# KAN feed-forward, causal attention, gated scan and expert-choice MoE for 16 sequences

A Trainium2 kernel in Tile, and a series of changes to it. Each change is traced through the code, then its result is given.

The first phase runs KAN, attention, KAN and a final layer norm per batch as Python generators, interleaved by `step` and `turn()`. `tc.manual_schedule` holds PE, Activation, DVE and Pool to the order in which the code emits their instructions. For each `b` a loop of 44 passes steps `weights(b)` and `maxima(b + 1)` and then every generator in `sides`, among them `stage_in(b + 2)` from i = 0, `outputs` from i = 11, 22 and 33, and `stage_out(b - 1)` from i = 13. Tiles come from pools with few slots, and the PSUM pools together fill eight banks. Later phases pick tokens per expert, run the expert MLPs, a scan layer and a second round of experts.

## The inputs

The reference program's inputs, by name, type and shape:

~~~text
L0_attn_x: float32 [16, 512, 128]
L0_attn_Wq: float32 [128, 128]
L0_attn_Wk: float32 [128, 32]
L0_attn_Wv: float32 [128, 32]
L0_attn_Wo: float32 [128, 128]
L0_ffn_Win: float32 [128, 64]
L0_ffn_bin_: float32 [64]
L0_ffn_W1: float32 [64, 16]
L0_ffn_b1: float32 [64, 16]
L0_ffn_W2: float32 [64, 16]
L0_ffn_b2: float32 [64]
L0_ffn_Wout: float32 [64, 128]
L0_ffn_bout: float32 [128]
L1_attn_W_toP: float32 [128, 64]
L1_attn_W_U: float32 [128, 64, 4]
L1_attn_W_F: float32 [128, 64]
L1_attn_W_V: float32 [64, 4]
L1_attn_W_lam: float32 [64, 64]
L1_attn_B_mat: float32 [64, 64]
L1_attn_C_mat: float32 [64, 64]
L1_attn_W_fromP: float32 [64, 128]
L1_ffn_gate_w: float32 [8, 128]
L1_ffn_w1: float32 [8, 128, 512]
L1_ffn_w2: float32 [8, 512, 128]
~~~

## The kernel

This version passes the check below.

~~~python
from contextlib import ExitStack
import concourse.bass as bass
import concourse.tile as tile
from concourse import mybir
from concourse.masks import make_causal_mask, make_identity
from concourse._compat import with_exitstack
F32 = mybir.dt.float32
U32 = mybir.dt.uint32
BF16 = mybir.dt.bfloat16
AF = mybir.ActivationFunctionType
ALU = mybir.AluOpType
AX = mybir.AxisListType
P = 128
S = 512
NT = S // P
D = 128
M = 64
HALF = 8
HD = 8
NR = 4
NG = 4
NH = NR * NG
NQP = 10
MXR = 96
E = 8
F = 512
NF = F // P
CAP = 128
EPS = 1e-5
NEG = -1.0e30
@with_exitstack
def tile_macaron(
    ctx: ExitStack,
    tc: tile.TileContext,
    x_in, wq_in, wk_in, wv_in, wo_in,
    win_in, bin_in, kw1_in, kb1_in, kw2_in, kb2_in, wout_in, bout_in,
    wtop_in, wu_in, wf_in, wvv_in, wlam_in, bmat_in, cmat_in, wfrom_in,
    gate_in, mw1_in, mw2_in,
    rope_in, rows_in,
    out,
):
    nc = tc.nc
    B = x_in.shape[0]
    PSUM = bass.MemoryType.PSUM
    const = ctx.enter_context(tc.tile_pool(name="const", bufs=1))
    x = []
    for b in range(B):
        xt = const.tile([P, NT, D], F32, name=f"x{b}")
        nc.sync.dma_start(out=xt, in_=x_in[b].rearrange("(c p) d -> p c d", p=P))
        x.append(xt)
    xnd = [tc.dram_tile([S, D], F32, name=f"xnd{b}") for b in range(B)]
    ident = const.tile([P, P], F32, name="ident")
    make_identity(nc, ident)
    mhalf = const.tile([P, NT], F32, name="mhalf")
    nc.gpsimd.memset(mhalf, -0.5)
    gate_sb = const.tile([E, D], F32, name="gate_sb")
    nc.scalar.dma_start(out=gate_sb, in_=gate_in)
    gateT = const.tile([D, E], F32, name="gateT")
    scores = const.tile([P, NT, B, E], F32, name="scores")
    probs = const.tile([P, NT, B * E], F32, name="probs")
    tokT = const.tile([CAP, B * E], F32, name="tokT")
    tokI = const.tile([CAP, B * E], U32, name="tokI")
    gainT = const.tile([CAP, B * E], F32, name="gainT")
    def layernorm(small, xt, dst):
        st = small.tile([P, NT, 6], F32, name="ln_st")
        mv = small.tile([P, NT, 2], F32, name="ln_mv")
        for c in range(NT):
            nc.vector.bn_stats(out=st[:, c, :], in_=xt[:, c, :])
        for c in range(NT):
            nc.vector.bn_aggr(out=mv[:, c, :], in_=st[:, c, :])
        ve = small.tile([P, NT], F32, name="ln_ve")
        nc.vector.tensor_scalar_add(ve, mv[:, :, 1], EPS)
        rstd = small.tile([P, NT], F32, name="ln_rstd")
        nc.gpsimd.tensor_tensor(rstd, ve, mhalf, ALU.pow)
        for c in range(NT):
            nc.vector.tensor_scalar(
                dst[:, c, :], xt[:, c, :], mv[:, c, 0:1], rstd[:, c : c + 1],
                ALU.subtract, ALU.mult,
            )
    def transposed(psum, tag, src, dst, copy):
        ps = psum.tile([P, NT, P], F32, name="ps_t", tag=tag)
        for c in range(NT):
            nc.tensor.transpose(ps[:, c, :], src[:, c, :], ident)
        copy(dst, ps.rearrange("p c q -> p (c q)"))
    def gate_scores(psum, tag, xnT, b):
        ps = psum.tile([P, NT, E], F32, name="ps_g", tag=tag)
        for c in range(NT):
            nc.tensor.matmul(ps[:, c, :], lhsT=xnT[:, bass.ts(c, P)], rhs=gateT, start=True, stop=True)
        nc.vector.tensor_copy(scores[:, :, b, :], ps)
    with ExitStack() as ph:
        cst = ph.enter_context(tc.tile_pool(name="p1_const", bufs=1))
        small = ph.enter_context(tc.tile_pool(name="p1_small", bufs=4))
        w2p = ph.enter_context(tc.tile_pool(name="p1_w2", bufs=2))
        w1p = ph.enter_context(tc.tile_pool(name="p1_w1", bufs=1))
        vap = ph.enter_context(tc.tile_pool(name="p1_va", bufs=3))
        hp = ph.enter_context(tc.tile_pool(name="p1_h", bufs=4))
        ptp = ph.enter_context(tc.tile_pool(name="p1_pt", bufs=2))
        mm = ph.enter_context(tc.tile_pool(name="p1_mm", bufs=2, space=PSUM))
        avp = ph.enter_context(tc.tile_pool(name="p1_av", bufs=1, space=PSUM))
        kap = ph.enter_context(tc.tile_pool(name="p1_ka", bufs=1, space=PSUM))
        scp = ph.enter_context(tc.tile_pool(name="p1_sc", bufs=2, space=PSUM))
        stp = ph.enter_context(tc.tile_pool(name="p1_st", bufs=2, space=PSUM))
        win = cst.tile([D, 2, M], F32, name="win")
        binc = cst.tile([P, 1], F32, name="binc")
        kw1 = cst.tile([P, HALF], F32, name="kw1")
        kb1 = cst.tile([P, HALF], F32, name="kb1")
        kw2 = cst.tile([P, HALF], F32, name="kw2")
        for a in range(2):
            rows = slice(a * M, (a + 1) * M)
            cols = slice(a * HALF, (a + 1) * HALF)
            nc.scalar.dma_start(out=win[:, a, :], in_=win_in)
            nc.scalar.dma_start(out=binc[rows, :], in_=bin_in.unsqueeze(1))
            nc.scalar.dma_start(out=kw1[rows, :], in_=kw1_in[:, cols])
            nc.scalar.dma_start(out=kb1[rows, :], in_=kb1_in[:, cols])
            nc.scalar.dma_start(out=kw2[rows, :], in_=kw2_in[:, cols])
        kb2 = cst.tile([M, 1], F32, name="kb2")
        nc.scalar.dma_start(out=kb2, in_=kb2_in.unsqueeze(1))
        wout = cst.tile([P, D], F32, name="wout")
        for a in range(2):
            nc.scalar.dma_start(out=wout[a * M : (a + 1) * M, :], in_=wout_in)
        bout = cst.tile([1, D], F32, name="bout")
        nc.scalar.dma_start(out=bout, in_=bout_in.unsqueeze(0))
        rbias = cst.tile([P, HALF], F32, name="rbias")
        nc.vector.scalar_tensor_tensor(rbias, in0=kw1, scalar=binc, in1=kb1, op0=ALU.mult, op1=ALU.add)
        w2w = cst.tile([P, HALF, D], F32, name="w2w")
        for u in range(HALF):
            nc.vector.tensor_scalar(w2w[:, u, :], wout, kw2[:, u : u + 1], 0.5, ALU.mult, ALU.mult)
        ones = cst.tile([1, P], F32, name="ones1")
        nc.gpsimd.memset(ones, 1.0)
        kcr = cst.tile([1, D], F32, name="kcr")
        kcst = cst.tile([P, NT, D], F32, name="kcst")
        KR = NR * HD
        wq = cst.tile([D, NH, HD], F32, name="wq")
        nc.scalar.dma_start(out=wq, in_=wq_in.rearrange("k (h d) -> k h d", d=HD))
        wk = cst.tile([D, 2, NR, HD], F32, name="wk")
        nc.scalar.dma_start(out=wk[:, 0, :, :], in_=wk_in.rearrange("k (h d) -> k h d", d=HD))
        wv = cst.tile([D, KR], F32, name="wv")
        nc.scalar.dma_start(out=wv, in_=wv_in)
        wo = cst.tile([D, D], F32, name="wo")
        nc.scalar.dma_start(out=wo, in_=wo_in)
        rope = cst.tile([P, 2, S], F32, name="rope")
        nc.scalar.dma_start(out=rope, in_=rope_in)
        hh = HD // 2
        wqr = cst.tile([D, NH, HD], F32, name="wqr")
        nc.vector.tensor_copy(wqr[:, :, 0:hh], wq[:, :, hh:HD])
        nc.vector.tensor_copy(wqr[:, :, hh:HD], wq[:, :, 0:hh])
        nc.vector.tensor_copy(wk[:, 1, :, 0:hh], wk[:, 0, :, hh:HD])
        nc.vector.tensor_copy(wk[:, 1, :, hh:HD], wk[:, 0, :, 0:hh])
        identb = cst.tile([P, P], BF16, name="identb")
        make_identity(nc, identb)
        causal = cst.tile([P, P], BF16, name="causal")
        make_causal_mask(nc, causal, NEG)
        QP, KP = [], []
        for i in range(NQP):
            t = cst.tile([P, NG, S], BF16, name=f"qp{i}")
            nc.gpsimd.memset(t[MXR - 32 : MXR, :, :], 0.0)
            QP.append(t)
        for i in range(3):
            t = cst.tile([P, NR, S], BF16, name=f"kp{i}")
            nc.vector.memset(t[MXR - 32 : MXR, :, :], 0.0)
            nc.vector.memset(t[MXR : MXR + 3, :, :], 1.0)
            KP.append(t)
        ROWS = slice(0, MXR + 3)
        def packed(b):
            return [QP[(NR * b + r) % NQP] for r in range(NR)], KP[b % 3]
        psg = mm.tile([D, E], F32, name="ps_gate", tag="mm")
        nc.tensor.transpose(psg, gate_sb, ident[0:E, 0:E])
        nc.vector.tensor_copy(gateT, psg)
        psc = mm.tile([1, D], F32, name="ps_kc", tag="mm")
        nc.tensor.matmul(psc, lhsT=kb2, rhs=wout[0:M, :], start=True, stop=True)
        nc.vector.tensor_add(kcr, psc, bout)
        psc = mm.tile([P, D], F32, name="ps_kc2", tag="mm")
        nc.tensor.matmul(psc, lhsT=ones, rhs=kcr, start=True, stop=True)
        for c in range(NT):
            nc.vector.tensor_scalar_mul(kcst[:, c, :], psc, 0.5)
        def norm(xt):
            st = small.tile([P, NT, 6], F32, name="ln_st")
            mv = small.tile([P, NT, 2], F32, name="ln_mv")
            for c in range(NT):
                nc.vector.bn_stats(out=st[:, c, :], in_=xt[:, c, :])
            yield
            for c in range(NT):
                nc.vector.bn_aggr(out=mv[:, c, :], in_=st[:, c, :])
            rstd = small.tile([P, NT], F32, name="ln_rstd")
            nc.vector.tensor_scalar_add(rstd, mv[:, :, 1], EPS)
            nc.gpsimd.tensor_tensor(rstd, rstd, mhalf, ALU.pow)
            yield
            yield
            xl = w2p.tile([P, NT, D], F32, name="kan_x")
            for c in range(NT):
                nc.vector.tensor_scalar(xl[:, c, :], xt[:, c, :], mv[:, c, 0:1], rstd[:, c : c + 1],
                                        ALU.subtract, ALU.mult)
            yield
            yield
            xT = yield from turned(xl, "kan_xT", w2p)
            return xl, xT
        def turned(src, name, pool):
            ps = mm.tile([P, NT, P], F32, name="ps_t", tag="mm")
            for c in range(NT):
                nc.tensor.transpose(ps[:, c, :], src[:, c, :], ident)
            yield
            dst = pool.tile([P, S], F32, name=name)
            nc.scalar.copy(dst, ps.rearrange("p c q -> p (c q)"))
            yield
            return dst
        def kan(b):
            _, xT = yield from norm(x[b])
            nc.gpsimd.tensor_tensor(x[b], x[b], kcst, ALU.add)
            ps = mm.tile([P, S], F32, name="ps_s", tag="mm")
            nc.tensor.matmul(ps, lhsT=win.rearrange("d a m -> d (a m)"), rhs=xT, start=True, stop=True)
            yield
            sk = w2p.tile([P, S], F32, name="kan_s")
            nc.scalar.copy(sk, ps)
            yield
            po = kap.tile([P, NT, D], F32, name="ps_ko")
            for u in range(HALF):
                h = hp.tile([P, S], F32, name="kan_h")
                nc.scalar.activation(h, sk, AF.Relu, bias=rbias[:, u : u + 1], scale=kw1[:, u : u + 1])
                yield
                for c in range(NT):
                    nc.tensor.matmul(po[:, c, :], lhsT=h[:, bass.ts(c, P)], rhs=w2w[:, u, :],
                                     start=(u == 0 and c == 0), stop=(u == HALF - 1), skip_group_check=True)
                yield
            nc.vector.tensor_add(x[b], po, x[b])
            yield
        def parts(src, r, dst, copies):
            copies(dst[:, 0, :], src)
            yield
            nc.gpsimd.tensor_tensor(r, src, dst[:, 0, :], ALU.subtract)
            yield
            copies(dst[:, 1, :], r)
            yield
            nc.gpsimd.tensor_tensor(dst[:, 2, :], r, dst[:, 1, :], ALU.subtract)
            yield
        def pack(to, scr, rows, first):
            for i in range(3):
                for j in range(3):
                    w = scr[i if first else j][rows]
                    k = (i * 3 + j) * HD
                    nc.sync.dma_start(out=to[k : k + HD, :, :], in_=w.rearrange("(h d) t -> d h t", d=HD))
        def attn_in(b, st):
            _, xT = yield from norm(x[b])
            pk = mm.tile([2 * KR, S], F32, name="ps_pk", tag="mm")
            nc.tensor.matmul(pk, lhsT=wk.rearrange("k w h d -> k (w h d)"), rhs=xT, start=True, stop=True)
            yield
            ka = w1p.tile([KR, S], F32, name="rope_ka")
            nc.vector.tensor_mul(ka, pk[0:KR, :], rope[0:KR, 0, :])
            kb = w1p.tile([KR, S], F32, name="rope_kb")
            nc.vector.tensor_mul(kb, pk[KR : 2 * KR, :], rope[KR : 2 * KR, 1, :])
            pa = mm.tile([P, S], F32, name="ps_pa", tag="mm")
            nc.tensor.matmul(pa, lhsT=wq.rearrange("k h d -> k (h d)"), rhs=xT, start=True, stop=True)
            yield
            k = w1p.tile([KR, S], F32, name="k")
            nc.gpsimd.tensor_tensor(k, ka, kb, ALU.add)
            ta = w1p.tile([P, S], F32, name="rope_a")
            nc.vector.tensor_mul(ta, pa, rope[:, 0, :])
            pb = mm.tile([P, S], F32, name="ps_pb", tag="mm")
            nc.tensor.matmul(pb, lhsT=wqr.rearrange("k h d -> k (h d)"), rhs=xT, start=True, stop=True)
            yield
            tb = w1p.tile([P, S], F32, name="rope_b")
            nc.vector.tensor_mul(tb, pb, rope[:, 1, :])
            pv = mm.tile([P, NT, KR], F32, name="ps_v", tag="mm")
            for c in range(NT):
                nc.tensor.matmul(pv[:, c, :], lhsT=xT[:, bass.ts(c, P)], rhs=wv, start=True, stop=True)
            yield
            q = w1p.tile([P, S], F32, name="q")
            nc.gpsimd.tensor_tensor(q, ta, tb, ALU.add)
            kpart = w1p.tile([KR, 3, S], BF16, name="kpart")
            kp_steps = parts(k, ka, kpart, nc.gpsimd.tensor_copy)
            step(kp_steps)
            va = vap.tile([P, NT, NR, 32], F32, name="va")
            nc.gpsimd.memset(va[:, :, :, HD:32], 0.0)
            nc.gpsimd.memset(va[:, :, :, HD : HD + 1], 1.0)
            nc.vector.tensor_copy(va[:, :, :, 0:HD], pv.rearrange("p c (r d) -> p c r d", d=HD))
            st["va"] = va
            yield
            qpart = w1p.tile([P, 3, S], BF16, name="qpart")
            qp_steps = parts(q, ta, qpart, nc.scalar.copy)
            while step(qp_steps):
                step(kp_steps)
                yield
            run(kp_steps)
            qp, kp = packed(b)
            scr = tc.dram_tile([3, KR, S], BF16, name=f"ks{b}")
            nc.sync.dma_start(out=scr.rearrange("i p t -> p i t"), in_=kpart)
            pack(kp, scr, slice(0, KR), False)
            scr = tc.dram_tile([3, P, S], BF16, name=f"qs{b}")
            nc.sync.dma_start(out=scr.rearrange("i p t -> p i t"), in_=qpart)
            for r in range(NR):
                while taken[0] < NR * b + r - NQP + 1:
                    yield
                pack(qp[r], scr, slice(32 * r, 32 * r + 32), True)
            yield
        def stage_in(b, st):
            yield from kan(b)
            yield from attn_in(b, st)
        BANKS = [(3, (0,)), (3, (1,)), (3, (2,)), (3, (3,)), (2, (0,)), (2, (1,)), (2, (2,)), (2, (3,)),
                 (1, (0, 1)), (1, (2, 3)), (0, (0, 1, 2, 3))]
        def in_bank(ps, gs):
            return ps.rearrange("p (u w) -> p u w", w=S // len(gs))
        def maxima(b, st):
            qp, kp = packed(b)
            for half in range(2):
                mneg = w2p.tile([P, NT, NH // 2], F32, name="mneg")
                for r in (2 * half, 2 * half + 1):
                    for c, gs in BANKS:
                        n = (c + 1) * P
                        v = in_bank(scp.tile([P, S], F32, name="ps_sc"), gs)
                        nc.tensor.matmul(v[:, :, n - P : n], lhsT=identb,
                                         rhs=causal.unsqueeze(1).to_broadcast([P, len(gs), P]),
                                         start=True, stop=False, skip_group_check=True)
                        for u, g in enumerate(gs):
                            nc.tensor.matmul(v[:, u, 0:n], lhsT=qp[r][0 : 9 * HD, g, bass.ts(c, P)],
                                             rhs=kp[0 : 9 * HD, r, 0:n],
                                             start=False, stop=(u == len(gs) - 1), skip_group_check=True)
                        h = (r % 2) * NG + gs[0]
                        nc.vector.tensor_reduce(mneg[:, c, h : h + len(gs)], v[:, :, 0:n], AX.X, ALU.max, negate=True)
                        yield
                max_rows(b, half, mneg)
        def max_rows(b, half, mneg):
            H2 = NH // 2
            ms = w2p.tile([P, NT, 3, H2], BF16, name="ms")
            r = w2p.tile([P, NT, H2], F32, name="ms_r")
            nc.vector.tensor_copy(ms[:, :, 0, :], mneg)
            nc.vector.tensor_sub(r, mneg, ms[:, :, 0, :])
            nc.vector.tensor_copy(ms[:, :, 1, :], r)
            nc.vector.tensor_sub(ms[:, :, 2, :], r, ms[:, :, 1, :])
            pm = mm.tile([3 * H2, NT, P], BF16, name="ps_m", tag="mm")
            for c in range(NT):
                nc.tensor.transpose(pm[:, c, :], ms[:, c, :, :].rearrange("p i h -> p (i h)"), identb)
            mr = w2p.tile([3 * H2, S], BF16, name="mr")
            nc.vector.tensor_copy(mr, pm.rearrange("p c q -> p (c q)"))
            scr = tc.dram_tile([3, H2, S], BF16, name=f"ms{b}_{half}")
            nc.sync.dma_start(out=scr.rearrange("i h t -> (i h) t"), in_=mr)
            for k in range(2):
                nc.sync.dma_start(out=packed(b)[0][2 * half + k][MXR : MXR + 3, :, :],
                                  in_=scr[:, k * NG : (k + 1) * NG, :])
        OFF = [0, 512, 896, 1152]
        def weights(b, st):
            qp, kp = packed(b)
            st["pt"] = {}
            for r in range(NR):
                pt = ptp.tile([P, NG, 1280], F32, name="pt")
                st["pt"][r] = pt
                for c, gs in BANKS:
                    c = NT - 1 - c
                    n = S - c * P
                    v = in_bank(stp.tile([P, S], F32, name="ps_st"), gs)
                    for u, g in enumerate(gs):
                        nc.tensor.matmul(v[:, u, 0:n], lhsT=kp[ROWS, r, bass.ts(c, P)],
                                         rhs=qp[r][ROWS, g, c * P : S], start=True, stop=True)
                    o = pt[:, gs[0] : gs[0] + len(gs), OFF[c] : OFF[c] + n]
                    nc.scalar.activation(o, v[:, :, 0:n], AF.Exp, scale=HD ** -0.5)
                    dg = o[:, :, 0:P]
                    nc.gpsimd.affine_select(out=dg, in_=dg, compare_op=ALU.is_ge, fill=0.0, base=0,
                                            pattern=[[0, len(gs)], [1, P]], channel_multiplier=-1)
                    if c == NT - 1:
                        taken[0] = NR * b + r + 1
                    yield
        def outputs(b, st, r):
            pt, va, y = st["pt"].pop(r), st["va"], st["y"]
            yield
            yield
            po = avp.tile([P, S], F32, name="ps_av")
            for c in range(NT):
                n = S - c * P
                for g in range(NG):
                    nc.tensor.matmul(po[32 * g : 32 * g + 32, c * P : S], lhsT=va[:, c, r, :],
                                     rhs=pt[:, g, OFF[c] : OFF[c] + n], start=(c == 0), stop=(c == NT - 1))
                yield
            oT = w2p.tile([P, NT, P], F32, name="oT")
            nc.scalar.copy(oT.rearrange("p c q -> p (c q)"), po)
            yield
            pq = mm.tile([P, NT, NG, 32], F32, name="ps_oq", tag="mm")
            for c in range(NT):
                nc.tensor.transpose(pq[:, c, :, :].rearrange("p r w -> p (r w)"), oT[:, c, :], ident)
            yield
            rd = small.tile([P, NT, NG, 1], F32, name="rden")
            nc.vector.reciprocal(rd, pq[:, :, :, HD : HD + 1])
            nc.vector.tensor_mul(y[:, :, r, :, :], pq[:, :, :, 0:HD], rd.to_broadcast([P, NT, NG, HD]))
            yield
        def stage_out(b, st):
            yT = yield from turned(st["y"].rearrange("p c r g d -> p c (r g d)"), "yT", w1p)
            po = mm.tile([P, NT, D], F32, name="ps_o", tag="mm")
            for c in range(NT):
                nc.tensor.matmul(po[:, c, :], lhsT=yT[:, bass.ts(c, P)], rhs=wo, start=True, stop=True)
            yield
            nc.vector.tensor_add(x[b], po, x[b])
            yield
            yield from kan(b)
            xn, xT = yield from norm(x[b])
            nc.sync.dma_start(out=xnd[b].rearrange("(c p) d -> p c d", p=P), in_=xn)
            ps = mm.tile([P, NT, E], F32, name="ps_g", tag="mm")
            for c in range(NT):
                nc.tensor.matmul(ps[:, c, :], lhsT=xT[:, bass.ts(c, P)], rhs=gateT, start=True, stop=True)
            yield
            nc.vector.tensor_copy(scores[:, :, b, :], ps)
            yield
        def step(g):
            return g is not None and next(g, g) is not g
        def run(g):
            while step(g):
                pass
        ph.enter_context(tc.manual_schedule(engines={
            mybir.EngineType.PE, mybir.EngineType.Activation, mybir.EngineType.DVE, mybir.EngineType.Pool}))
        taken = [0]
        sts = [dict() for _ in range(B)]
        run(stage_in(0, sts[0]))
        run(maxima(0, sts[0]))
        run(stage_in(1, sts[1]))
        sides = []
        def turn():
            sides[:] = [g for g in sides if step(g)]
        for b in range(B):
            sts[b]["y"] = w2p.tile([P, NT, NR, NG, HD], F32, name="y")
            wts = weights(b, sts[b])
            mxs = maxima(b + 1, sts[b + 1]) if b + 1 < B else None
            if b + 2 < B:
                sides.append(stage_in(b + 2, sts[b + 2]))
                into = sides[-1]
            for i in range(NR * len(BANKS)):
                step(wts)
                step(mxs)
                if i % len(BANKS) == 0 and i:
                    sides.append(outputs(b, sts[b], i // len(BANKS) - 1))
                if i == 13 and b > 0:
                    sides.append(stage_out(b - 1, sts[b - 1]))
                turn()
            run(mxs)
            sides.append(outputs(b, sts[b], NR - 1))
            while b + 2 < B and into in sides:
                turn()
        while sides:
            turn()
        sides.append(stage_out(B - 1, sts[B - 1]))
        while sides:
            turn()
    wexp = ctx.enter_context(tc.tile_pool(name="wexp", bufs=1))
    mw1 = wexp.tile([D, E, F], F32, name="mw1")
    mw2 = wexp.tile([P, E, NF, D], F32, name="mw2")
    for e in range(E):
        nc.scalar.dma_start(out=mw1[:, e, :], in_=mw1_in[e])
        nc.sync.dma_start(out=mw2[:, e, :, :], in_=mw2_in[e].rearrange("(c p) d -> p c d", p=P))
    def experts(last):
        with ExitStack() as ph:
            cst = ph.enter_context(tc.tile_pool(name="moe_const", bufs=1))
            gp = ph.enter_context(tc.tile_pool(name="moe_g", bufs=3))
            wp = ph.enter_context(tc.tile_pool(name="moe_w", bufs=2))
            hp = ph.enter_context(tc.tile_pool(name="moe_h", bufs=3))
            mm = ph.enter_context(tc.tile_pool(name="moe_mm", bufs=2, space=PSUM))
            php = ph.enter_context(tc.tile_pool(name="moe_ph", bufs=2, space=PSUM))
            pyp = ph.enter_context(tc.tile_pool(name="moe_py", bufs=2, space=PSUM))
            pacc = ph.enter_context(tc.tile_pool(name="moe_acc", bufs=2, space=PSUM))
            iota = cst.tile([P, S], F32, name="iota")
            nc.gpsimd.iota(iota, pattern=[[1, S]], base=0, channel_multiplier=0,
                           allow_small_or_imprecise_dtypes=True)
            mx = cst.tile([P, NT * B], F32, name="mx")
            sc3 = scores.rearrange("p c b e -> p (c b) e")
            pr3 = probs.rearrange("p c (b e) -> p (c b) e", e=E)
            nc.vector.tensor_reduce(mx, sc3, AX.X, ALU.max)
            nc.vector.tensor_sub(pr3, sc3, mx.unsqueeze(2).to_broadcast([P, NT * B, E]))
            nc.scalar.activation(pr3, pr3, AF.Exp)
            sm = cst.tile([P, NT * B], F32, name="sm")
            nc.vector.tensor_reduce(sm, pr3, AX.X, ALU.add)
            rs = cst.tile([P, NT * B], F32, name="rs")
            nc.vector.reciprocal(rs, sm)
            nc.vector.tensor_mul(pr3, pr3, rs.unsqueeze(2).to_broadcast([P, NT * B, E]))
            wk = cst.tile([P, S], F32, name="wk")
            transposed(mm, "mm", probs, wk, nc.vector.tensor_copy)
            gain = cst.tile([P, CAP], F32, name="gain")
            tok = cst.tile([P, CAP], U32, name="tok")
            for i in range(CAP // 8):
                m8 = gain[:, bass.ts(i, 8)]
                nc.vector.max(out=m8, in_=wk)
                nc.vector.max_index(tok[:, bass.ts(i, 8)], m8, wk)
                nc.vector.match_replace(out=wk, in_to_replace=m8, in_values=wk, imm_value=-1.0)
            tokf = cst.tile([P, CAP], F32, name="tokf")
            nc.vector.tensor_copy(tokf, tok)
            ps = mm.tile([P, 2, P], F32, name="ps_r", tag="mm")
            nc.tensor.transpose(ps[:, 0, :], tokf, ident)
            nc.tensor.transpose(ps[:, 1, :], gain, ident)
            nc.vector.tensor_copy(tokT, ps[:, 0, :])
            nc.vector.tensor_copy(tokI, ps[:, 0, :])
            nc.vector.tensor_scalar_mul(gainT, ps[:, 1, :], 0.5)
            def fetch(b):
                xg = gp.tile([CAP, E, D], F32, name="xg")
                for e in range(E):
                    n = b * E + e
                    nc.gpsimd.indirect_dma_start(
                        out=xg[:, e, :], out_offset=None, in_=xnd[b],
                        in_offset=bass.IndirectOffsetOnAxis(ap=tokI[:, n : n + 1], axis=0),
                    )
                return xg
            def dispatch(b, xg):
                xinT = wp.tile([D, E, CAP], F32, name="xinT")
                for half in range(2):
                    copy = nc.vector.tensor_copy if half else nc.scalar.copy
                    sl = slice(half * 4, half * 4 + 4)
                    transposed(mm, "mm", xg[:, sl, :], xinT[:, sl, :].rearrange("d e j -> d (e j)"), copy)
                return xinT
            def mlp(b, xinT):
                acc = pacc.tile([P, NT, D], F32, name="acc")
                hs, ys = {}, {}
                for step in range(E + 2):
                    if step < E:
                        e = step
                        pst = php.tile([P, NF, CAP], F32, name="ps_h")
                        for f in range(NF):
                            nc.tensor.matmul(pst[:, f, :], lhsT=mw1[:, e, bass.ts(f, P)],
                                             rhs=xinT[:, e, :], start=True, stop=True)
                        h = hp.tile([P, NF, CAP], F32, name="h")
                        nc.scalar.activation(h, pst, AF.Gelu)
                        hs[e] = h
                    if 1 <= step <= E:
                        e = step - 1
                        n = b * E + e
                        sel = hp.tile([CAP, S], F32, name="sel")
                        nc.vector.tensor_scalar(sel, iota, tokT[:, n : n + 1], None, ALU.is_equal)
                        h = hs.pop(e)
                        py = pyp.tile([CAP, D], F32, name="ps_y")
                        for f in range(NF):
                            nc.tensor.matmul(py, lhsT=h[:, f, :], rhs=mw2[:, e, f, :],
                                             start=(f == 0), stop=(f == NF - 1))
                        ye = hp.tile([CAP, D], F32, name="ye")
                        nc.vector.tensor_scalar_mul(ye, py, gainT[:, n : n + 1])
                        ys[e] = ye, sel
                    if step >= 2:
                        e = step - 2
                        ye, sel = ys.pop(e)
                        for c in range(NT):
                            nc.tensor.matmul(acc[:, c, :], lhsT=sel[:, bass.ts(c, P)], rhs=ye,
                                             start=(e == 0 and c == 0), stop=(e == E - 1),
                                             skip_group_check=True)
                nc.vector.tensor_add(x[b], acc, x[b])
                if last:
                    nc.sync.dma_start(out=out[b].rearrange("(c p) d -> p c d", p=P), in_=x[b])
            xgs = [fetch(0), fetch(1)]
            ready = dispatch(0, xgs.pop(0))
            for b in range(B):
                now = ready
                if b + 2 < B:
                    xgs.append(fetch(b + 2))
                if b + 1 < B:
                    ready = dispatch(b + 1, xgs.pop(0))
                mlp(b, now)
    experts(last=False)
    with ExitStack() as ph:
        cst = ph.enter_context(tc.tile_pool(name="ssm_const", bufs=1))
        small = ph.enter_context(tc.tile_pool(name="ssm_small", bufs=4))
        wp = ph.enter_context(tc.tile_pool(name="ssm_w", bufs=3))
        mm = ph.enter_context(tc.tile_pool(name="ssm_mm", bufs=8, space=PSUM))
        wu = cst.tile([D, M, 4], F32, name="wu")
        nc.scalar.dma_start(out=wu, in_=wu_in)
        wvb = cst.tile([D, M, 4], F32, name="wvb")
        nc.sync.dma_start(out=wvb.rearrange("p m a -> p (m a)"),
                          in_=wvv_in.rearrange("m a -> (m a)").partition_broadcast(P))
        weff = cst.tile([D, M], F32, name="weff")
        nc.scalar.dma_start(out=weff, in_=wtop_in)
        wf = cst.tile([D, M], F32, name="wf")
        nc.scalar.dma_start(out=wf, in_=wf_in)
        blocks = []
        for name, src in (("wlam", wlam_in), ("bmat", bmat_in), ("cmat", cmat_in)):
            t = cst.tile([P, P], F32, name=name)
            nc.gpsimd.memset(t, 0.0)
            for a in range(2):
                nc.sync.dma_start(out=t[a * M : (a + 1) * M, a * M : (a + 1) * M], in_=src)
            blocks.append(t)
        wlam, bmat, cmat = blocks
        wfrom = cst.tile([P, D], F32, name="wfrom")
        for a in range(2):
            nc.scalar.dma_start(out=wfrom[a * M : (a + 1) * M, :], in_=wfrom_in)
        nc.vector.tensor_mul(wu, wu, wvb)
        ws = cst.tile([D, M], F32, name="ws")
        nc.vector.tensor_reduce(ws, wu, AX.X, ALU.add)
        nc.vector.tensor_add(weff, weff, ws)
        for pair in range(B // 2):
            pt = mm.tile([P, S], F32, name="ps_t2", tag="mm")
            pf = mm.tile([P, S], F32, name="ps_f", tag="mm")
            for a in range(2):
                b = 2 * pair + a
                xl = wp.tile([P, NT, D], F32, name="xl")
                layernorm(small, x[b], xl)
                xT = wp.tile([D, S], F32, name="xT")
                transposed(mm, "mm", xl, xT, nc.scalar.copy)
                rows = slice(a * M, (a + 1) * M)
                nc.tensor.matmul(pt[rows, :], lhsT=weff, rhs=xT, start=True, stop=True)
                nc.tensor.matmul(pf[rows, :], lhsT=wf, rhs=xT, start=True, stop=True)
            t = wp.tile([P, S], F32, name="t")
            nc.vector.tensor_copy(t, pt)
            fg = wp.tile([P, S], F32, name="fg")
            nc.scalar.activation(fg, pf, AF.Sigmoid)
            pl = mm.tile([P, S], F32, name="ps_l", tag="mm")
            nc.tensor.matmul(pl, lhsT=wlam, rhs=fg, start=True, stop=True)
            lam = wp.tile([P, S], F32, name="lam")
            nc.scalar.activation(lam, pl, AF.Sigmoid)
            pu = mm.tile([P, S], F32, name="ps_u", tag="mm")
            nc.tensor.matmul(pu, lhsT=bmat, rhs=t, start=True, stop=True)
            s = wp.tile([P, S], F32, name="s")
            nc.vector.tensor_tensor_scan(s, lam, pu, 0.0, ALU.mult, ALU.add)
            pc = mm.tile([P, S], F32, name="ps_c2", tag="mm")
            nc.tensor.matmul(pc, lhsT=cmat, rhs=s, start=True, stop=True)
            tt = wp.tile([P, S], F32, name="tt")
            nc.vector.tensor_add(tt, pc, t)
            for a in range(2):
                b = 2 * pair + a
                rows = slice(a * M, (a + 1) * M)
                po = mm.tile([P, NT, D], F32, name="ps_h2", tag="mm")
                for c in range(NT):
                    nc.tensor.matmul(po[:, c, :], lhsT=tt[rows, bass.ts(c, P)], rhs=wfrom[rows, :],
                                     start=True, stop=True)
                nc.vector.tensor_add(x[b], po, x[b])
                xn = wp.tile([P, NT, D], F32, name="xl")
                layernorm(small, x[b], xn)
                nc.sync.dma_start(out=xnd[b].rearrange("(c p) d -> p c d", p=P), in_=xn)
                xT = wp.tile([D, S], F32, name="xT")
                transposed(mm, "mm", xn, xT, nc.scalar.copy)
                gate_scores(mm, "mm", xT, b)
    experts(last=True)
_INS = [
    "L0_attn_x", "L0_attn_Wq", "L0_attn_Wk", "L0_attn_Wv", "L0_attn_Wo",
    "L0_ffn_Win", "L0_ffn_bin_", "L0_ffn_W1", "L0_ffn_b1", "L0_ffn_W2", "L0_ffn_b2",
    "L0_ffn_Wout", "L0_ffn_bout",
    "L1_attn_W_toP", "L1_attn_W_U", "L1_attn_W_F", "L1_attn_W_V", "L1_attn_W_lam",
    "L1_attn_B_mat", "L1_attn_C_mat", "L1_attn_W_fromP",
    "L1_ffn_gate_w", "L1_ffn_w1", "L1_ffn_w2",
]
_OUTS = [((16, 512, 128), "float32")]
def _constants():
    import numpy as np
    f = np.float32
    half = HD // 2
    inv = (f(1.0) / np.power(f(10000.0), np.arange(half, dtype=f) / f(half))).astype(f)
    fr = (np.arange(S, dtype=f)[None, :] * inv[:, None]).astype(f)
    cos, sin = np.cos(fr).astype(f), np.sin(fr).astype(f)
    d = np.arange(P) % HD
    rope = np.stack([cos[d % half], np.where((d < half)[:, None], -sin[d % half], sin[d % half])], axis=1)
    w = np.arange(P) % 32
    rows = np.stack(
        [w // 8 == g for g in range(NG)] + [w < 16, w == 16, w >= 16, w == 0], axis=1
    )
    return {"rope": np.ascontiguousarray(rope, dtype=f), "rows": np.ascontiguousarray(rows.astype(f))}
def kernel(**inputs):
    import numpy as _np
    import concourse.bacc as _bacc
    import concourse.tile as _tile
    from concourse import mybir as _mybir
    from concourse.bass_utils import run_bass_kernel_spmd as _run
    nc = _bacc.Bacc("TRN2", target_bir_lowering=False, num_devices=1)
    given = {name: _np.ascontiguousarray(inputs[name]) for name in _INS}
    given.update(_constants())
    arrays, args = {}, []
    for name, a in given.items():
        arrays[f"in_{name}_dram"] = a
        args.append(nc.dram_tensor(f"in_{name}_dram", a.shape, _mybir.dt.from_np(a.dtype), kind="ExternalInput").ap())
    for i, (shape, dtype) in enumerate(_OUTS):
        dt = _mybir.dt.from_np(_np.dtype(dtype))
        args.append(nc.dram_tensor(f"out_{i}_dram", shape, dt, kind="ExternalOutput").ap())
    with _tile.TileContext(nc) as tc:
        tile_macaron(tc, *args)
    r = _run(nc, [arrays], core_ids=[0])
    got = tuple(r.results[0][f"out_{i}_dram"] for i in range(len(_OUTS)))
    return got[0]
~~~

## The check

Each version is built for the chip and then run in the instruction-level simulator with its race detector on. The run must end, and the outputs must be finite and agree with the reference within bounds. A version can fail by a data race (a PSUM bank conflict among them), a semaphore race, a deadlock, NaN or inf, wrong values, a read of memory that it has not written, or a refusal by the build. The simulator fills memory that was never written with NaN and refuses most reads of bytes that still belong to an earlier tile. Tile gives a tile its slot at its first write; tiles of one tag take their slots in the order in which the code first writes them, while other ready work may be reordered; a deadlock over slots is found when the kernel is built.

## Change 1, to the kernel above

~~~diff
--- before.py
+++ after.py
@@ -212,7 +212,7 @@
             sk = w2p.tile([P, S], F32, name="kan_s")
             nc.scalar.copy(sk, ps)
             yield
-            po = kap.tile([P, NT, D], F32, name="ps_ko")
+            po = mm.tile([P, NT, D], F32, name="ps_ko", tag="mm")
             for u in range(HALF):
                 h = hp.tile([P, S], F32, name="kan_h")
                 nc.scalar.activation(h, sk, AF.Relu, bias=rbias[:, u : u + 1], scale=kw1[:, u : u + 1])
~~~

The change takes the accumulator `ps_ko` of `kan` from the two-slot `mm` pool under the tag `mm` in place of its own one-slot pool `kap`. Two things are to be checked: whether no PE instruction waits for an `mm` slot whose release comes later in PE's own order while `ps_ko` stays open across yields, and whether `kan` calls of `stage_in` and `stage_out` that overlap leave `mm` enough slots.

`stage_in(b + 2)` takes one step per pass. Its 11th step (i = 10) holds the first `ps_ko` matmuls, its 26th (i = 25) the `tensor_add` that reads them. Meanwhile other `mm` tiles live, first write to last read: `ps_t` 13–14, `ps_o` 15–16, `ps_oq` 18–19, `ps_m` inside i = 22 before `turn()`, `ps_t` 22–23, `ps_s` 24–25. Each is read before the next is written, so the second slot serves them in turn, and PE waits only for readers already emitted on Activation or DVE.

`stage_out(b - 1)` starts at i = 13. Its `ps_ko` is written in step 15 (i = 27) and read in step 30 (i = 42), so the two accumulators never overlap. Beside it stand `ps_oq` 29–30, `ps_t` 31–32, `ps_pk` 33–34, `ps_pa` 34–35, `ps_pb` 35–36, `ps_v` 36–37 and `ps_oq` 40–41. Where two meet in one pass, the DVE read is emitted before the new matmul.

`start=(u == 0 and c == 0)` clears the whole reused bank's bits, as the Trainium skill's page "PSUM — Partial Sum Buffer" states, so earlier tenants leave nothing to accumulate on.

Verdict: it passes the check.

Result: the version passed the check.

## Change 2, to the kernel above

~~~diff
--- before.py
+++ after.py
@@ -92,7 +92,6 @@
         small = ph.enter_context(tc.tile_pool(name="p1_small", bufs=4))
         w2p = ph.enter_context(tc.tile_pool(name="p1_w2", bufs=2))
         w1p = ph.enter_context(tc.tile_pool(name="p1_w1", bufs=1))
-        vap = ph.enter_context(tc.tile_pool(name="p1_va", bufs=3))
         hp = ph.enter_context(tc.tile_pool(name="p1_h", bufs=4))
         ptp = ph.enter_context(tc.tile_pool(name="p1_pt", bufs=2))
         mm = ph.enter_context(tc.tile_pool(name="p1_mm", bufs=2, space=PSUM))
@@ -268,7 +267,7 @@
             kpart = w1p.tile([KR, 3, S], BF16, name="kpart")
             kp_steps = parts(k, ka, kpart, nc.gpsimd.tensor_copy)
             step(kp_steps)
-            va = vap.tile([P, NT, NR, 32], F32, name="va")
+            va = w2p.tile([P, NT, NR, 32], F32, name="va")
             nc.gpsimd.memset(va[:, :, :, HD:32], 0.0)
             nc.gpsimd.memset(va[:, :, :, HD : HD + 1], 1.0)
             nc.vector.tensor_copy(va[:, :, :, 0:HD], pv.rearrange("p c (r d) -> p c r d", d=HD))
~~~

The change removes the three-slot pool `vap` and allocates `va` from the two-slot pool `w2p`. Two things are to be checked: whether the `va` of batch `b` has had its last read in `outputs` before `stage_in(b + 2)` must write its own, and whether the Pool memsets of `va` wait on nothing that needs an `affine_select` issued later on Pool.

`stage_in(2)` takes one step per pass of the b = 0 loop. `kan` uses 26 steps, `norm` 7 and the projections 4, so `va` is first written in step 38, at i = 37. The two `w2p` slots then hold the `va` of batches 0 and 1. Batch 0's is last read by `outputs(0, 3)`, which is appended only after that loop, so its matmuls stand on PE behind everything up to i = 43.

DVE therefore stops at `nc.vector.tensor_copy(va[:, :, :, 0:HD], ...)`. Its order is fixed, so the `tensor_reduce` calls of `maxima(1)` at i = 38 and 39 wait behind it. Their two `ps_sc` tiles fill `scp`, and PE stops at the i = 40 matmul, which wants a third. PE never reaches `outputs(0, 3)`, so no `va` is released: the circle is closed.

The Pool memsets want the same slot. Behind them on Pool stand the `affine_select` calls of i = 38 to 43, which finish the `pt` of r = 3 that `outputs(0, 3)` reads. That closes a second circle, and the build finds the deadlock.

Verdict: it deadlocks.

Result: the version deadlocked.

~~~text
DeadlockException: Deadlock detected!
Tile va_1426 (needed by I-1429, InstTensorCopy from kernel.py::273) is waiting for a slot of tag 'va' (without tag= or offset=, a tile's tag is its name) of pool 'p1_w2' (bufs=2); all of that tag's slots are held by va_391, va_814.
Tile ps_sc_1465 (needed by I-1466, InstMatmult from kernel.py::308) is waiting for a slot of tag 'ps_sc' (without tag= or offset=, a tile's tag is its name) of pool 'p1_sc' (bufs=2); all of that tag's slots are held by ps_sc_1438, ps_sc_1453.
If the tiles on a line above must be live at the same time, raise bufs= for their tag or give some of them another tag.
  line 657, in kernel: with _tile.TileContext(nc) as tc:
~~~

## Change 3, to the kernel above

~~~diff
--- before.py
+++ after.py
@@ -361,7 +361,7 @@
             pt, va, y = st["pt"].pop(r), st["va"], st["y"]
             yield
             yield
-            po = avp.tile([P, S], F32, name="ps_av")
+            po = mm.tile([P, S], F32, name="ps_av", tag="mm")
             for c in range(NT):
                 n = S - c * P
                 for g in range(NG):
~~~

The change allocates the attention accumulator `ps_av` in `outputs` from the shared two-slot `mm` tag in place of the one-slot pool `avp`. Two things are to be checked: whether every `mm` tile that other generators first write while `ps_av` is open can get a slot without waiting on later work of the same engine, and whether `ps_av` keeps its bank until `oT` is copied.

`outputs` first writes `ps_av` in its third step, finishes its matmuls in the sixth and copies `oT` in the seventh. For r = 0, 1, 2 that spans i = 13–17, 24–28 and 35–39. Beside it live `ps_t` 13–14 and `ps_o` 15–16, then `ps_s` 24–25, then `ps_pb` 35–36 and `ps_v` 36–37: one at a time, so two slots serve.

`outputs(b - 1, 3)` spans i = 2–6, with `sides` ordered `stage_out(b - 2)`, `outputs`, `stage_in(b + 2)`. At i = 6 `ps_g` comes up while `ps_av` and `stage_in`'s `ps_t` hold both slots. PE waits for the copy into `oT`, the next Activation instruction emitted. That copy needs only matmuls of i ≤ 5, ahead of `ps_g` on PE, so the wait ends.

`ps_av` is 512 F32 per partition, one bank, held until its last accessor, the `oT` copy. Each `g` owns one 32-partition quadrant, and its c = 0 matmul covers all 512 columns. The Trainium skill's page "PSUM — Partial Sum Buffer" limits a clear to the written bank and quadrants, so groups in the other `mm` bank leave these sums alone.

Verdict: it passes the check.

Result: the version passed the check.

## Change 4, to the kernel above

~~~diff
--- before.py
+++ after.py
@@ -384,17 +384,16 @@
             po = mm.tile([P, NT, D], F32, name="ps_o", tag="mm")
             for c in range(NT):
                 nc.tensor.matmul(po[:, c, :], lhsT=yT[:, bass.ts(c, P)], rhs=wo, start=True, stop=True)
-            yield
             nc.vector.tensor_add(x[b], po, x[b])
             yield
             yield from kan(b)
-            xn, xT = yield from norm(x[b])
+            xn = w2p.tile([P, NT, D], F32, name="kan_x")
+            layernorm(small, x[b], xn)
             nc.sync.dma_start(out=xnd[b].rearrange("(c p) d -> p c d", p=P), in_=xn)
-            ps = mm.tile([P, NT, E], F32, name="ps_g", tag="mm")
-            for c in range(NT):
-                nc.tensor.matmul(ps[:, c, :], lhsT=xT[:, bass.ts(c, P)], rhs=gateT, start=True, stop=True)
-            yield
-            nc.vector.tensor_copy(scores[:, :, b, :], ps)
+            yield
+            xT = w2p.tile([D, S], F32, name="kan_xT")
+            transposed(mm, "mm", xn, xT, nc.scalar.copy)
+            gate_scores(mm, "mm", xT, b)
             yield
         def step(g):
             return g is not None and next(g, g) is not g
~~~

The change rewrites the end of `stage_out` with `layernorm`, `transposed` and `gate_scores` in place of `norm` and inline matmuls, and drops several yields. Two things are to be checked: whether each wait between DVE, Pool, PE and Activation in the merged steps is met by instructions earlier in their engines' orders, and whether the `kan_x` and `kan_xT` slots are released before these tiles are written.

In the third step of `stage_out` the `ps_o` matmuls precede the DVE add. `kan` takes steps 4 to 29, so `layernorm` falls at i = 42 and the transposes and gate at i = 43. The Pool `pow` needs `ln_ve`, just emitted on DVE, and stands behind `affine_select` calls whose matmuls and exponentials are already issued. Transposes, Activation copy, gate matmuls and DVE copy each read a result emitted before them, so every data wait points backwards.

PSUM slots follow. At i = 22 `kan`'s `ps_t` (21–22) leaves one `mm` slot for `ps_m`. `ps_ko` starts at i = 26, after `stage_in`'s add at i = 25 empties `kap`. At i = 43 the previous `mm` tile, `ps_oq` (40–41), has been read, so `ps_t` and `ps_g` take both slots.

`kan_x` is written at i = 3, 19, 29 and 42 and transposed at 5, 21, 31 and 43; the `xnd` DMA waits for nothing emitted after `xn`. `kan_xT` is written at 6, 22, 32 and 43 and last read at 7, 23, 36 and 43. Each tile's PE reads are emitted before the next write, within two slots.

Verdict: it passes the check.

Result: the version passed the check.

## Change 5, on top of change 3

~~~diff
--- before.py
+++ after.py
@@ -92,12 +92,9 @@
         small = ph.enter_context(tc.tile_pool(name="p1_small", bufs=4))
         w2p = ph.enter_context(tc.tile_pool(name="p1_w2", bufs=2))
         w1p = ph.enter_context(tc.tile_pool(name="p1_w1", bufs=1))
-        vap = ph.enter_context(tc.tile_pool(name="p1_va", bufs=3))
         hp = ph.enter_context(tc.tile_pool(name="p1_h", bufs=4))
         ptp = ph.enter_context(tc.tile_pool(name="p1_pt", bufs=2))
-        mm = ph.enter_context(tc.tile_pool(name="p1_mm", bufs=2, space=PSUM))
-        avp = ph.enter_context(tc.tile_pool(name="p1_av", bufs=1, space=PSUM))
-        kap = ph.enter_context(tc.tile_pool(name="p1_ka", bufs=1, space=PSUM))
+        mm = ph.enter_context(tc.tile_pool(name="p1_mm", bufs=4, space=PSUM))
         scp = ph.enter_context(tc.tile_pool(name="p1_sc", bufs=2, space=PSUM))
         stp = ph.enter_context(tc.tile_pool(name="p1_st", bufs=2, space=PSUM))
         win = cst.tile([D, 2, M], F32, name="win")
@@ -212,7 +209,7 @@
             sk = w2p.tile([P, S], F32, name="kan_s")
             nc.scalar.copy(sk, ps)
             yield
-            po = kap.tile([P, NT, D], F32, name="ps_ko")
+            po = mm.tile([P, NT, D], F32, name="ps_ko", tag="mm")
             for u in range(HALF):
                 h = hp.tile([P, S], F32, name="kan_h")
                 nc.scalar.activation(h, sk, AF.Relu, bias=rbias[:, u : u + 1], scale=kw1[:, u : u + 1])
@@ -268,7 +265,7 @@
             kpart = w1p.tile([KR, 3, S], BF16, name="kpart")
             kp_steps = parts(k, ka, kpart, nc.gpsimd.tensor_copy)
             step(kp_steps)
-            va = vap.tile([P, NT, NR, 32], F32, name="va")
+            va = w2p.tile([P, NT, NR, 32], F32, name="va")
             nc.gpsimd.memset(va[:, :, :, HD:32], 0.0)
             nc.gpsimd.memset(va[:, :, :, HD : HD + 1], 1.0)
             nc.vector.tensor_copy(va[:, :, :, 0:HD], pv.rearrange("p c (r d) -> p c r d", d=HD))
@@ -430,8 +427,6 @@
             sides.append(outputs(b, sts[b], NR - 1))
             while b + 2 < B and into in sides:
                 turn()
-        while sides:
-            turn()
         sides.append(stage_out(B - 1, sts[B - 1]))
         while sides:
             turn()
~~~

The change merges `kap` into a four-slot `mm` pool, drops the pools `avp` and `vap`, moves `va` to `w2p`, and removes the loop that drains `sides` before the last `stage_out`. Two things are to be checked: whether two `va` slots cover all batches live at once under the fixed engine order, and whether `outputs` has written all of `y` before `stage_out(B - 1)` reads it.

`va` now comes from `w2p`, with two slots. In the b = 0 loop `stage_in(2)` reaches its `va` in step 38, at i = 37, when the slots hold the `va` of batches 0 and 1. Batch 0's is still needed by `outputs(0, 3)`, appended only after the 44 passes.

DVE stops at the copy into `va`. Behind it stand the `tensor_reduce` calls of `maxima(1)` at i = 38 and 39, whose two `ps_sc` tiles fill `scp`. PE then stops at the i = 40 matmul, which wants a third `ps_sc`. The `outputs(0, 3)` matmuls lie further along PE's fixed order, so batch 0's `va` is never released and the circle closes. Four `mm` slots change nothing on this path.

The second place holds a separate fault. Without the drain loop, `stage_out(15)` joins `sides` while `outputs(15, 3)` has not begun. Its first step transposes `y`; `outputs` writes `y[:, :, r, :, :]` for r = 3 only in its ninth step, so that slice is read too early. The build meets the slot deadlock first, before any value is computed.

Verdict: it deadlocks.

Result: the version deadlocked.

~~~text
DeadlockException: Deadlock detected!
Tile va_1420 (needed by I-1423, InstTensorCopy from kernel.py::271) is waiting for a slot of tag 'va' (without tag= or offset=, a tile's tag is its name) of pool 'p1_w2' (bufs=2); all of that tag's slots are held by va_385, va_808.
Tile ps_sc_1459 (needed by I-1460, InstMatmult from kernel.py::306) is waiting for a slot of tag 'ps_sc' (without tag= or offset=, a tile's tag is its name) of pool 'p1_sc' (bufs=2); all of that tag's slots are held by ps_sc_1432, ps_sc_1447.
If the tiles on a line above must be live at the same time, raise bufs= for their tag or give some of them another tag.
  line 653, in kernel: with _tile.TileContext(nc) as tc:
~~~

## Change 6, to the kernel above

~~~diff
--- before.py
+++ after.py
@@ -216,7 +216,6 @@
             for u in range(HALF):
                 h = hp.tile([P, S], F32, name="kan_h")
                 nc.scalar.activation(h, sk, AF.Relu, bias=rbias[:, u : u + 1], scale=kw1[:, u : u + 1])
-                yield
                 for c in range(NT):
                     nc.tensor.matmul(po[:, c, :], lhsT=h[:, bass.ts(c, P)], rhs=w2w[:, u, :],
                                      start=(u == 0 and c == 0), stop=(u == HALF - 1), skip_group_check=True)
@@ -225,13 +224,9 @@
             yield
         def parts(src, r, dst, copies):
             copies(dst[:, 0, :], src)
-            yield
             nc.gpsimd.tensor_tensor(r, src, dst[:, 0, :], ALU.subtract)
-            yield
             copies(dst[:, 1, :], r)
-            yield
-            nc.gpsimd.tensor_tensor(dst[:, 2, :], r, dst[:, 1, :], ALU.subtract)
-            yield
+            nc.vector.tensor_tensor(dst[:, 2, :], r, dst[:, 1, :], ALU.subtract)
         def pack(to, scr, rows, first):
             for i in range(3):
                 for j in range(3):
@@ -239,10 +234,25 @@
                     k = (i * 3 + j) * HD
                     nc.sync.dma_start(out=to[k : k + HD, :, :], in_=w.rearrange("(h d) t -> d h t", d=HD))
         def attn_in(b, st):
-            _, xT = yield from norm(x[b])
+            xl = w2p.tile([P, NT, D], F32, name="kan_x")
+            layernorm(small, x[b], xl)
+            yield
+            xT = w2p.tile([D, S], F32, name="kan_xT")
+            transposed(mm, "mm", xl, xT, nc.scalar.copy)
+            yield
+            pa = mm.tile([P, S], F32, name="ps_pa", tag="mm")
+            nc.tensor.matmul(pa, lhsT=wq.rearrange("k h d -> k (h d)"), rhs=xT, start=True, stop=True)
+            ta = w1p.tile([P, S], F32, name="rope_a")
+            nc.vector.tensor_mul(ta, pa, rope[:, 0, :])
+            pb = mm.tile([P, S], F32, name="ps_pb", tag="mm")
+            nc.tensor.matmul(pb, lhsT=wqr.rearrange("k h d -> k (h d)"), rhs=xT, start=True, stop=True)
+            tb = w1p.tile([P, S], F32, name="rope_b")
+            nc.vector.tensor_mul(tb, pb, rope[:, 1, :])
+            q = w1p.tile([P, S], F32, name="q")
+            nc.gpsimd.tensor_tensor(q, ta, tb, ALU.add)
+            yield
             pk = mm.tile([2 * KR, S], F32, name="ps_pk", tag="mm")
             nc.tensor.matmul(pk, lhsT=wk.rearrange("k w h d -> k (w h d)"), rhs=xT, start=True, stop=True)
-            yield
             ka = w1p.tile([KR, S], F32, name="rope_ka")
             nc.vector.tensor_mul(ka, pk[0:KR, :], rope[0:KR, 0, :])
             kb = w1p.tile([KR, S], F32, name="rope_kb")
~~~

The change removes yields from `kan` and `parts`, moves the last subtraction of `parts` to DVE, and adds a query projection early in `attn_in`, leaving the later one in place. Two things are to be checked: whether the repeated `rope_a`, `rope_b` and `q` tiles can reuse their single `w1p` slots in engine order, and whether `step` and `run` handle what `parts` now returns.

`kan` now has 18 steps, so the early projection is step 21 of `stage_in`, at i = 20. DVE writes `rope_a` and `rope_b`; only the Pool add into `q` reads them. DVE writes the second pair at i = 22 and 23, after that add is emitted. The first `q` has no reader, and Pool writes the second at i = 24. The second `rope_a` and `q` serve `parts` at i = 25, before the next batch's i = 20.

`mm` holds at most two tiles, among others `ps_oq` beside `ps_s` 7–8, `ps_oq` 18–19 beside `ps_t` inside 19, `ps_pa` and `ps_pb` inside 20, `ps_pk` inside 21, `ps_pa` 21–22 beside `ps_m`, `ps_pb` then `ps_v` beside `stage_out`'s `ps_t` 22–23, `ps_s` 24–25, and `ps_oq` beside `stage_out`'s `ps_t` 40–41, then `ps_g` 42–43. `ps_ko` spans 9–17 and 26–34, so `kap` suffices.

`parts` contains no yield now, so a call emits its four operations at once and returns None. `step(None)` is False by `g is not None`; the `while` body is skipped and `run` ends. The DVE subtraction follows both its inputs. At i = 25 the packing of r = 3 needs `taken` at 4b + 2, set at i = 21.

Verdict: it passes the check.

Result: the version passed the check.
